# A change to a kernel

A Trainium2 kernel in raw Bass. Each change is traced through the code before it is run; then its result is given, and at the end why.

## The inputs

From the reference program:

~~~python
kernel_name = 'mk_xattn_ffn_d2_seqx_r4_0d2c97'
~~~

The reference program's inputs, by name, type and shape:

~~~text
x: float32 [4, 512, 256]
ctx_768: float32 [4, 1601, 192]
mask_BxS_bf1: bool [4, 512]
mask_BxS2_bf1: bool [4, 1601]
L0_xattn_Wq: float32 [256, 256]
L0_xattn_bq: float32 [256]
L0_xattn_Wk: float32 [192, 256]
L0_xattn_bk: float32 [256]
L0_xattn_Wv: float32 [192, 256]
L0_xattn_bv: float32 [256]
L0_xattn_Wo: float32 [256, 256]
L0_xattn_bo: float32 [256]
L0_ffn_Wg: float32 [256, 8]
L0_ffn_W11: float32 [8, 256, 512]
L0_ffn_W12: float32 [8, 256, 512]
L0_ffn_W2: float32 [8, 512, 256]
L1_xattn_Wq: float32 [256, 128]
L1_xattn_Wk: float32 [192, 128]
L1_xattn_Wv: float32 [192, 256]
L1_xattn_W_film_in: float32 [256, 512]
L1_xattn_b_film_in: float32 [512]
L1_xattn_W_film_out: float32 [256, 512]
L1_xattn_b_film_out: float32 [512]
L1_xattn_g_norm_in: float32 [256]
L1_xattn_b_norm_in: float32 [256]
L1_xattn_g_norm_out: float32 [256]
L1_xattn_b_norm_out: float32 [256]
L1_xattn_g_ffn: float32 [256]
L1_xattn_b_ffn: float32 [256]
L1_xattn_W1: float32 [256, 1024]
L1_xattn_b1: float32 [1024]
L1_xattn_W2: float32 [1024, 256]
L1_xattn_b2: float32 [256]
L1_xattn_log_dt: float32 [256]
L1_xattn_A_re: float32 [256, 64]
L1_xattn_A_im: float32 [256, 64]
L1_xattn_C_re: float32 [256, 64]
L1_xattn_C_im: float32 [256, 64]
L1_xattn_D_skip: float32 [256]
L1_xattn_mod_gate: float32 []
L1_ffn_Wq: float32 [16, 64, 256]
L1_ffn_Wk: float32 [16, 64, 256]
L1_ffn_Wv: float32 [8, 64, 256]
L1_ffn_Ws: float32 [16, 8, 256]
L1_ffn_Wd: float32 [16, 8, 256]
L1_ffn_Wo: float32 [8, 256, 64]
~~~

## The kernel

This version passes the check below. Parts that the changes do not touch are left out, as marked.

~~~python
from contextlib import ExitStack
import numpy as np
import concourse.bass as bass
from concourse import mybir
F32 = mybir.dt.float32
BF16 = mybir.dt.bfloat16
U8 = mybir.dt.uint8
I32 = mybir.dt.int32
ALU = mybir.AluOpType
ACT = mybir.ActivationFunctionType
AX = mybir.AxisListType
P = 128
NBATCH, SEQ, DIM = 4, 512, 256
QUARTER = 32
TILES = SEQ // P
DCH = DIM // P
# ... lines 17 to 38 left out
HID = 4 * DIM
HCH = HID // P
# ... lines 41 to 48 left out
def program(nc, a, dbg=None):
    ctx = ExitStack()
    with ctx:
        def sb(name, shape, dt=F32):
            return ctx.enter_context(nc.sbuf_tensor("sb_" + name, shape, dt))
        sems = []
        def sem(name):
            s = ctx.enter_context(nc.semaphore(name))
            sems.append(s)
            return s
        x = sb("x", [P, TILES, DIM])
        xt = sb("xt", [P, TILES, DIM])
        xn = sb("xn", [P, TILES, DIM])
# ... lines 62 to 76 left out
        norm_g = sb("norm_g", [P, 3, DIM])
        norm_b = sb("norm_b", [P, 3, DIM])
        b1 = sb("b1", [P, HCH])
        b2 = sb("b2", [P, DIM])
# ... lines 81 to 90 left out
        eps = sb("eps", [P, 1])
        quarter = sb("quarter", [P, 1])
        ln_stats = sb("ln_stats", [P, TILES, 6])
        ln_mv = sb("ln_mv", [P, TILES, 2])
        ln_std = sb("ln_std", [P, TILES])
        ln_rstd = sb("ln_rstd", [P, TILES])
# ... lines 97 to 119 left out
        ps = ctx.enter_context(nc.psum_tensor("ps", [P, 8, 512], F32))
# ... lines 121 to 133 left out
        assert o <= CTX_AT
# ... lines 135 to 140 left out
        assert o <= ARENA
# ... lines 142 to 150 left out
        assert o <= CTX_AT
# ... lines 152 to 174 left out
        assert o <= CTX_AT
# ... lines 176 to 179 left out
        NEG, SUM, WEIGHT = range(3)
# ... lines 181 to 185 left out
        assert o <= ARENA - 1024 - SEQ // P * 2 * SEQ
# ... lines 187 to 190 left out
        f_in = at(o, [TILES, 2 * DIM]); f_out = at(o + 2048, [TILES, 2 * DIM]); o += 4096
        spec = at(o, [FCH, DIM]); o += FCH * DIM
        ptmp = at(o, [2, 4, DIM]); o += 8 * DIM
        dtmp = at(o, [TILES, DIM]); o += TILES * DIM
        wf1 = at(o, [DCH, HID]); o += DCH * HID
        wf2 = at(o, [HCH, DIM]); o += HCH * DIM
        assert o <= ARENA - 1024 - 6656
        hid_end = HCH * SEQ
        hid = at(0, [HCH, SEQ])
# ... lines 200 to 206 left out
        assert o == ARENA
# ... lines 208 to 229 left out
        assert o <= CTX_AT, o
        o = ARENA - 1024 - 6656
        assert o <= AFTER_CTX
# ... lines 233 to 236 left out
        assert o <= ARENA - 1024 - 1024
# ... lines 238 to 249 left out
        assert o <= ARENA
# ... lines 251 to 262 left out
        def once(name):
            return ctx.enter_context(nc.semaphore(name))
        in_x, in_ctx = once("in_x"), once("in_ctx")
        in_var, in_dev, in_xn, in_step = once("in_var"), once("in_dev"), once("in_xn"), once("in_step")
        in_xT_done, in_xT_ready = once("in_xT_done"), once("in_xT_ready")
        in_k_done, in_k_read, in_k_rest, in_k_mid, in_k_parts = (once("in_k_" + n) for n in ("done", "read", "rest", "mid", "parts"))
# ... lines 269 to 274 stand in the diff
        pads_ready = sem("pads_ready")
        v_step = sem("v_step")
        ln_var = sem("ln_var")
        ln_dev = sem("ln_dev")
        xn_ready = sem("xn_ready")
        xT_done = sem("xT_done")
# ... lines 281 to 355 left out
        h_done = sem("h_done")
# ... lines 357 to 379 left out
        o2_done = sem("o2_done")
        z_ready = sem("z_ready")
        zT_done = sem("zT_done")
# ... lines 383 to 389 stand in the diff
        def _(sp):
            def const(dst, src):
                sp.dma_start(dst, src).then_inc(consts, 16)
                NLOADS.append(1)
            def bcast(dst, src):
                const(dst, src.partition_broadcast(P))
# ... lines 396 to 422 left out
            for i in range(3):
                bcast(norm_g[:, i, :], a["norm_g"][i])
                bcast(norm_b[:, i, :], a["norm_b"][i])
            const(b1[:, :], a["b1"])
            bcast(b2[:, :], a["b2"])
# ... lines 428 to 450 left out
            with sp.Fori(0, NBATCH) as b:
                sp.dma_start(x[:, :, :], a["x"][b].rearrange("(t p) d -> p t d", p=P)).then_inc(loaded, 16)
                sp.dma_start(tmask8[:, :], a["tmask"][b].rearrange("p t -> p t")).then_inc(loaded, 16)
                for g in range(4):
                    hs = slice(4 * g, 4 * g + 4)
                    rows = slice(4 * g * D0, (4 * g + 4) * D0)
                    for i, part in enumerate(SPLIT_K):
                        sp.dma_start(k_stack[i * D0:(i + 1) * D0, hs, :],
                                     k_spill[b, part, rows].rearrange("(h d) k -> d h k", d=D0)).then_inc(stacked[g], 16)
                    for i, part in enumerate(SPLIT_Q):
                        sp.dma_start(q_stack[i * D0:(i + 1) * D0, hs, :],
                                     q_spill[b, part, rows].rearrange("(h d) k -> d h k", d=D0)).then_inc(stacked[g], 16)
# ... lines 463 to 478 left out
                sp.dma_start(wf2[:, :, :], a["wf2"].rearrange("(c p) f -> p c f", p=P)).then_inc(ff_loaded, 16)
# ... lines 480 to 485 left out
                sp.dma_start(ctxT[:, :, :], a["ctxT"][b + 1].rearrange("(c p) k -> p c k", p=P)).then_inc(ctx_loaded, 16)
                for t in range(TILES):
                    sp.wait_ge(out_ready, t + 1)
# ... lines 489 to 501 stand in the diff
        def mix_values(eng, g, tmp, link):
            hs = slice(4 * g * D2, (4 * g + 4) * D2)
            shape = [P, TILES, 4, D2]
            def heads(v):
                return v.rearrange("p t (h d) -> p t h d", d=D2)
            for e in range(E2):
                src = proj_v[:, :, e * D2:(e + 1) * D2].unsqueeze(2).to_broadcast(shape)
                mix = t_b.rearrange("p (t h) e -> p t h e", h=H2)[:, :, 4 * g:4 * g + 4, e].unsqueeze(3).to_broadcast(shape)
                link(eng.tensor_tensor(heads(tmp if e else v2[:, :, hs]), src, mix, ALU.mult))
                if e:
                    link(eng.tensor_tensor(v2[:, :, hs], v2[:, :, hs], tmp, ALU.add))
# ... lines 513 to 515 left out
        def _(pool):
# ... lines 517 to 536 left out
            with pool.Fori(0, NBATCH) as b:
# ... lines 538 to 549 left out
                def add_head(n):
                    t, h = n // H1, n % H1
                    if h:
# ... lines 553 to 556 left out
                        G.tensor_tensor(mean, mean, probs1[:, n % 3, 0:GKEYS], ALU.add).then_inc(p1_added, 1)
# ... lines 558 to 572 left out
                def link(ins):
                    steps[0] += 1
                    ins.then_inc(p_step, 1)
                    pool.wait_ge(p_step, steps[0])
# ... lines 577 to 594 left out
        def _(act):
# ... lines 596 to 602 left out
            A(s_t[9], s_t[9], ACT.Sin, scale=RAD, bias=quarter[:, 0:1]).then_inc(setup_a, 1)
            A(s_t[10], s_t[10], ACT.Sin, scale=RAD).then_inc(setup_a, 1)
            act.wait_ge(setup_v, 4)
            A(s_y, s_y, ACT.Sin, scale=RAD, bias=phase[:, 1:2]).then_inc(setup_a, 1)
            A(s_x, s_x, ACT.Sin, scale=RAD, bias=phase[:, 0:1]).then_inc(setup_a, 1)
            act.wait_ge(setup_v, 5)
            kw = k_w.rearrange("p a b -> p (a b)")
            A(kw, kw, ACT.Sin, scale=RAD, bias=phase[:, 0:1]).then_inc(setup_a, 1)
# ... lines 611 to 617 left out
            def in_deviation(n):
                act.wait_ge(in_var, TILES * n)
                A(ln_std[:, :], ln_mv[:, :, 1], ACT.Sqrt, bias=eps[:, 0:1]).then_inc(in_dev, 1)
            in_deviation(1)
            with act.Fori(0, NBATCH) as b:
# ... lines 623 to 630 left out
                for g in range(DCH):
                    A(q_f[:, g, :], ps[:, 6 + g, :], ACT.Identity, bias=bq0[:, g:g + 1], scale=D0 ** -0.5)
                    ins = A(q_p[:, 0, g, :], ps[:, 6 + g, :], ACT.Identity, bias=bq0[:, g:g + 1], scale=D0 ** -0.5)
                ins.then_inc(in_q_read, 1)
                n = 0
                for g in range(DCH):
                    for c0, w in COLS:
                        act.wait_ge(in_k_done, DCH * len(COLS) * b + n + 2)
                        A(k_f[:, g, c0:c0 + w], ps[:, n % 4, 0:w], ACT.Identity, bias=bk0[:, g:g + 1])
                        ins = A(k_p[:, 0, g, c0:c0 + w], ps[:, n % 4, 0:w], ACT.Identity, bias=bk0[:, g:g + 1])
# ... lines 641 to 667 left out
                            A(o_part[:, (h - 1) % 2, :], ps[:, 4 + (h - 1) % 2, :], ACT.Copy).then_inc(o0_ready, 1)
                act.wait_ge(pv0_done, H0 * KCH)
                act.wait_ge(o0_turned, H0 - 2)
                A(o_part[:, (H0 - 1) % 2, :], ps[:, 4 + (H0 - 1) % 2, :], ACT.Copy).then_inc(o0_ready, 1)
# ... lines 672 to 679 stand in the diff
                    for c in range(DCH):
                        n_xT[0] += 1
                        act.wait_ge(xT_done, n_xT[0])
                        A(xnT[:, c, :], ps[:, 4 + c, :], ACT.Copy).then_inc(xT_ready, 1)
                with act.If(use_general != 0):
# ... lines 685 to 695 left out
                deviation()
# ... lines 697 to 704 left out
                deviation()
# ... lines 706 to 736 left out
                for n in range(TILES * H1):
# ... lines 738 to 742 left out
                    bias = stat1[:, n % 3, NEG:NEG + 1]
                    A(probs1[:, n % 3, 0:GKEYS], s_sb[n % 4][:, 0:GKEYS], ACT.Exp, bias=bias).then_inc(e1_ready, 1)
                    act.wait_ge(count_done, n + 1)
                    A(kept_by_col[0:1, :], ps[0:1, 7, 3 * P:4 * P], ACT.Copy, accum_out=kept[0:1, n:n + 1]).then_inc(count_ready, 1)
                    A(top_e[:, n % 2, :], top[:, n % 2, :], ACT.Exp, bias=bias,
# ... lines 748 to 751 left out
                        attn_turned(act, A, n // H1 - 1)
                    if n % H1 == 0 and n > H1:
                        context_out(n // H1 - 2)
                context_out(TILES - 2)
# ... lines 756 to 768 stand in the diff
                    A(proj_v[:, t, :], ps[:, t, :], ACT.Copy).then_inc(pv_ready, 1)
                act.wait_ge(g2_read, 1)
                A(sig_v, gate_v, ACT.Sigmoid).then_inc(sig_ready, 1)
# ... lines 772 to 780 left out
                for n in range(NG + 2):
# ... lines 782 to 787 left out
                    if n < NG:
# ... lines 789 to 792 left out
                        A(p2[:, n % 4, :], ps[:, S2_BANKS[n % 4], :], ACT.Exp, bias=nmax2[:, t, h:h + 1],
# ... lines 794 to 801 left out
        def _(pe):
            mm, tr = nc.tensor.matmul, nc.tensor.transpose
            pe.wait_ge(setup_v, 7)
            for g in range(DIM // 4):
                ins = mm(ps[:, g // 8, (g % 8) * 4 * LA:(g % 8 + 1) * 4 * LA], k_w[:, 4 * g:4 * g + 4, :].rearrange("p d b -> p (d b)"),
# ... lines 807 to 809 left out
            for j in range(FCH):
                for c in range(SEQ // P):
                    ins = mm(ps[:, 2 + j // 2, (j % 2) * DIM:(j % 2 + 1) * DIM], dft_s[:, c, j * P:(j + 1) * P], k_time[:, c, :],
# ... lines 813 to 818 left out
            def in_turn(n):
                pe.wait_ge(in_xn, TILES * n + 1)
                for c in range(DCH):
                    for t in range(TILES):
                        ins = tr(ps[:, 4 + c, t * P:(t + 1) * P], xn[:, t, c * P:(c + 1) * P], ident[:, :])
                    ins.then_inc(in_xT_done, 1)
            in_turn(1)
            with pe.Fori(0, NBATCH) as b:
                pe.wait_ge(in_xT_ready, DCH * b + DCH)
                for g in range(DCH):
                    for c in range(DCH):
                        ins = mm(ps[:, 6 + g, :], wq0[:, c, g * P:(g + 1) * P], xnT[:, c, :], start=(c == 0), stop=(c == DCH - 1))
# ... lines 831 to 833 left out
                for g in range(DCH):
                    if g:
                        pe.wait_ge(in_k_read, DCH * b + g)
                    for c0, w in COLS:
                        for c in range(CTXCH):
                            ins = mm(ps[:, n % 4, 0:w], wk0[:, c, g * P:(g + 1) * P], ctxT[:, c, c0:c0 + w],
# ... lines 840 to 844 left out
                for g in range(DCH):
                    for j in range(P // QUARTER):
                        ins = mm(ps[QUARTER * j:QUARTER * (j + 1), 6, :], head_sum_w[:, g, :], q_sq[:, g, :], start=(g == 0), stop=(g == DCH - 1))
                ins.then_inc(in_norms_done, 1)
                pe.wait_ge(in_squares, 2 * b + 2 + 1)
                for g in range(DCH):
                    for j, (c0, w) in enumerate(COLS):
                        ins = mm(ps[QUARTER * j:QUARTER * (j + 1), 7, 0:w], head_sum_w[:, g, :], k_sq[:, g, c0:c0 + w],
# ... lines 853 to 858 left out
            mm(ps[0:1, 7, 0:1], bounded[:, :], ones[:, :], start=True, stop=True).then_inc(bounds_done, 1)
            pe.wait_ge(path_known, 1)
            use_general = pe.value_load(general[0:1, 0:1], min_val=0, max_val=1)
            def attend_bounded():
                NCK = H0 * KCH
                def pair(m):
                    if m >= 2:
                        pe.wait_ge(pair_probs, m - 1)
                    for i in range(2):
# ... lines 868 to 871 left out
                        ins = mm(ps[:, 2 * (m % 2) + i, :], k_stack[0:NSPLIT, h, k * P:(k + 1) * P], q_stack[0:NSPLIT, h, :],
                                 start=True, stop=True)
                    ins.then_inc(pair_scores, 1)
                def group(g):
                    pe.wait_ge(pair_probs, 2 * g + 2)
                    for n in range(4 * g, 4 * g + 4):
# ... lines 878 to 881 left out
                        ins = mm(ps[32 * j:32 * j + 32, 4 + h % 2, :], v0[:, k, h * V0W:(h + 1) * V0W], probs0[:, n % 8, :],
                                 start=(k < 4), stop=(k >= KCH - 4))
                    ins.then_inc(group_values, 1)
                def turn(h):
                    pe.wait_ge(head_out, h + 1)
                    if h >= 2:
                        pe.wait_ge(attn0_ready, h - 1)
                    for t in range(TILES):
                        ins = mm(ps[:, 6 + h % 2, t * V0W:(t + 1) * V0W], o_part[:, h % 2, t * P:(t + 1) * P],
                                 fold[:, :], start=True, stop=True)
                    ins.then_inc(head_turned, 1)
# ... lines 893 to 895 left out
                for g in range(NCK // 4):
# ... lines 897 to 900 left out
                    if 4 * (g - 1) >= KCH * (turned + 1):
                        turn(turned)
                        turned += 1
                for h in range(turned, H0):
                    turn(h)
            def attend_general():
                for g in range(4):
                    pe.wait_ge(stacked[g], 32 * NSPLIT // D0)
                for n in range(H0 * TILES):
# ... lines 910 to 912 left out
                    for j, (c0, w) in enumerate(COLS):
                        ins = mm(ps[:, 4 * (n % 2) + j, 0:w], q_stack[0:NSPLIT, h, t * P:(t + 1) * P],
# ... lines 915 to 922 left out
                def value_product(n):
# ... lines 924 to 928 left out
                    mm(ps[32 * j:32 * j + 32, 4 + h % 2, :], v0[0:KW[k], k, h * V0W:(h + 1) * V0W], probs0[0:KW[k], n % 4, :],
                       start=(k < 4), stop=(k >= KCH - 4)).then_inc(pv0_done, 1)
                def turn_head(h):
# ... lines 932 to 934 left out
                    for t in range(TILES):
                        ins = mm(ps[:, 7, (h % 4) * P + t * V0W:(h % 4) * P + (t + 1) * V0W], o_part[:, h % 2, t * P:(t + 1) * P],
# ... lines 937 to 940 left out
                for n in range(NCK + LAG):
                    if n < NCK:
                        h, k = n // KCH, n % KCH
                        if k == 0:
                            if h >= 1:
                                pe.wait_ge(low_ready, h)
                            mm(ps[:, 6, :], max_rows[:, :], q_stack[:, h, :], start=True, stop=True).then_inc(low_done, 1)
                        if n >= 4:
                            pe.wait_ge(t0_clipped, n - 3)
                        mm(ps[0:KW[k], n % 4, :], k_stack[:, h, k * P:k * P + KW[k]], q_stack[:, h, :],
# ... lines 951 to 953 left out
                    if n >= LAG:
                        value_product(n - LAG)
                turn_head(H0 - 1)
# ... lines 957 to 967 stand in the diff
                    if k >= 4:
                        pe.wait_ge(v0_ready, k - 3)
                    for c in range(CTXCH):
                        ins = mm(ps[0:KW[k], k % 4, 0:DIM], ctxT[:, c, k * P:k * P + KW[k]], wv0[:, c, :],
# ... lines 972 to 979 left out
                turn(attn0)
                pe.wait_ge(xT_ready, n_xT[0])
                for t in range(TILES):
                    for c in range(DCH):
                        ins = mm(ps[:, t, 0:DIM], xnT[:, c, t * P:(t + 1) * P], wo0[:, c, :], start=(c == 0), stop=(c == DCH - 1))
                    ins.then_inc(y0_done, 1)
                for n in range(len(COLS) + KCH):
                    if n >= 2:
                        pe.wait_ge(c_ready, n - 1)
                    for c in range(CTXCH):
                        if n < len(COLS):
                            c0, w = COLS[n]
                            ins = mm(ps[:, 6 + n % 2, 0:w], wk1[:, c, :], ctxT[:, c, c0:c0 + w], start=(c == 0), stop=(c == CTXCH - 1))
                        else:
                            k = n - len(COLS)
# ... lines 995 to 1002 stand in the diff
                        ins = mm(ps[:, 7, t * NEXP:(t + 1) * NEXP], xnT[:, c, t * P:(t + 1) * P], wg[:, c, :],
                                 start=(c == 0), stop=(c == DCH - 1))
                ins.then_inc(gl_done, 1)
                pe.wait_ge(x1_ready, TILES)
                def expert_down(e):
                    for t in range(TILES):
# ... lines 1009 to 1012 left out
                        for i in range(ICH):
                            ins = mm(ps[:, 4 + m % 4, 0:DIM], fused[:, e % 2, i * SEQ + t * P:i * SEQ + (t + 1) * P], w2e[e % 2][:, i, :],
                                     start=(i == 0), stop=(i == ICH - 1))
                        ins.then_inc(down_done, 1)
                for e in range(NEXP):
                    pe.wait_ge(w_loaded[e % 2], 48 * (e // 2 + 1))
                    for i in range(ICH):
# ... lines 1020 to 1022 left out
                        for j, w in enumerate((w11, w12)):
                            for c in range(DCH):
                                ins = mm(ps[:, 2 * (n % 2) + j, :], w[e % 2][:, c, i * P:(i + 1) * P], xnT[:, c, :],
                                         start=(c == 0), stop=(c == DCH - 1))
                        ins.then_inc(gv_done, 1)
                        if i == 1 and e >= 1:
# ... lines 1029 to 1036 stand in the diff
                ins.then_inc(q1_done, 1)
                pe.wait_ge(c_ready, len(COLS) + KCH)
                pe.wait_ge(q1_ready, H1)
                def scores(n):
# ... lines 1041 to 1043 left out
                    for j, (c0, w) in enumerate(COLS):
                        mm(ps[:, j, 0:w], q1z[:, h, t * P:(t + 1) * P], kT1[:, c0:c0 + w], start=True, stop=False)
                        ins = mm(ps[:, j, 0:w], ones_row[:, :], mask_row[0:1, c0:c0 + w], start=False, stop=True)
                    ins.then_inc(s1_done, 1)
                def count(n):
# ... lines 1049 to 1051 left out
                    for i in range(KCH):
                        k = -i % KCH
                        ins = mm(ps[0:1, 7, 3 * P:3 * P + KW[k]], ones_col[:, :], kept01[:, n % 2, k * P:k * P + KW[k]],
# ... lines 1055 to 1065 left out
                def context(t, c):
                    pe.wait_ge(aT_ready, 4 * t + 4)
                    for k in range(KCH):
                        ins = mm(ps[:, 4, c * P:(c + 1) * P], v1[0:KW[k], k, c * P:(c + 1) * P], attnT[0:KW[k], k, :],
# ... lines 1070 to 1095 left out
                def film(i):
                    for t in range(TILES):
# ... lines 1098 to 1100 left out
                        for c in range(DCH):
                            ins = mm(ps[:, n % 4, :], c_tT[:, c, t * P:(t + 1) * P], film_w[:, i, c, :], start=(c == 0), stop=(c == DCH - 1))
# ... lines 1103 to 1106 left out
                for j in range(FCH // 2):
                    for half in range(2):
                        for c in range(SEQ // P):
                            ins = mm(ps[:, 4 + j, half * DIM:(half + 1) * DIM], dft[:, c, (half * (FCH // 2) + j) * P:(half * (FCH // 2) + j + 1) * P],
# ... lines 1111 to 1113 left out
                pe.wait_ge(spec_ready, FCH // 2)
                pe.wait_ge(idft_loaded, 16)
                pe.wait_ge(film_read, 2 * TILES)
                for t in range(TILES):
# ... lines 1118 to 1125 stand in the diff
                    if i >= 4:
                        pe.wait_ge(h_ready, i - 3)
                    for c in range(DCH):
                        ins = mm(ps[:, i % 4, :], wf1[:, c, i * P:(i + 1) * P], xnT[:, c, :], start=(c == 0), stop=(c == DCH - 1))
                    ins.then_inc(h_done, 1)
                pe.wait_ge(h_ready, HCH)
                for t in range(TILES):
# ... lines 1133 to 1140 stand in the diff
                    for j in range(2):
                        for c in range(DCH):
                            ins = mm(ps[:, 6 + j, t * P:(t + 1) * P], xnT[:, c, t * P:(t + 1) * P], wsd[:, c, j * P:(j + 1) * P],
                                     start=(c == 0), stop=(c == DCH - 1))
                ins.then_inc(g2_done, 1)
                for t in range(TILES):
                    for c in range(DCH):
                        ins = mm(ps[:, t, :], xnT[:, c, t * P:(t + 1) * P], wv2[:, c, :], start=(c == 0), stop=(c == DCH - 1))
                    ins.then_inc(pv_done, 1)
                pe.wait_ge(pv_ready, TILES)
                for i in range(H2):
# ... lines 1152 to 1154 left out
                    for c in range(DCH):
                        ins = mm(ps[:, i % 4, :], w[:, c, (i // 2) * P:(i // 2 + 1) * P], xnT[:, c, :], start=(c == 0), stop=(c == DCH - 1))
# ... lines 1157 to 1166 left out
                def value2(n):
# ... lines 1168 to 1175 left out
                    for j in range(TILES):
                        ins = mm(ps[:, 4 + h % 2, t * D2:(t + 1) * D2], pT2[:, n % 2, j * P:(j + 1) * P],
                                 v2[:, j, h * D2:(h + 1) * D2], start=(j == 0), stop=(j == TILES - 1))
                    ins.then_inc(o2_done, 1)
                for n in range(NG + 3):
                    if n < NG:
# ... lines 1182 to 1184 left out
                        mm(ps[:, S2_BANKS[n % 4], :], q2z[:, h, t * P:(t + 1) * P], kT2[:, h // 2, :], start=True, stop=True).then_inc(s2_done, 1)
# ... lines 1186 to 1189 left out
                for t in range(TILES + 1):
# ... lines 1191 to 1197 left out
                    if t >= 1:
# ... lines 1199 to 1202 left out
                        for c in range(TILES):
                            ins = mm(ps[:, 6 + m % 2, 0:DIM], zT[:, m % 2, c * P:(c + 1) * P], wo2[:, c, :], start=(c == 0), stop=(c == TILES - 1))
# ... lines 1205 to 1207 left out
        def _(dve):
# ... lines 1209 to 1211 left out
            def setup_program():
# ... lines 1213 to 1215 left out
                def link(ins):
                    own[0] += 1
                    ins.then_inc(chain, 1)
                    dve.wait_ge(chain, own[0])
                def done(n):
                    count[0] += 1
                    assert count[0] == n
                    dve.drain().then_inc(setup_v, 1)
                link(V.memset(eps[:, :], LN_EPS))
# ... lines 1225 to 1237 left out
                def whole_turns(out, u, ahead):
                    return V.tensor_scalar(out, u, ahead, MAGIC, ALU.add, ALU.add)
                def back(out, whole, u):
                    return V.scalar_tensor_tensor(out, whole, MAGIC, u, ALU.subtract, ALU.subtract)
# ... lines 1242 to 1266 left out
                link(V.tensor_scalar(er, er, -1.0, None, ALU.add))
# ... lines 1268 to 1270 left out
                link(V.tensor_tensor(den, den, t0, ALU.add))
                link(V.reciprocal(den, den))
                def cmul(out, p, q, r, s, sign):
                    V.tensor_tensor(t0, p, q, ALU.mult)
                    link(V.tensor_tensor(t1, r, s, ALU.mult))
                    link(V.tensor_tensor(out, t0, t1, ALU.add if sign > 0 else ALU.subtract))
# ... lines 1277 to 1289 left out
                link(V.tensor_tensor(s_x, s_x, s_y, ALU.add))
# ... lines 1291 to 1320 left out
            def in_tokens(n):
                dve.wait_ge(in_x, 16 * n)
                dve.wait_ge(in_xT_done, DCH * (n - 1) + 1)
                for t in range(TILES):
                    V.bn_stats(ln_stats[:, t, :], x[:, t, :])
                dve.drain()
                for t in range(TILES):
                    V.bn_aggr(ln_mv[:, t, :], ln_stats[:, t, :]).then_inc(in_var, 1)
                dve.wait_ge(in_dev, n)
                V.reciprocal(ln_rstd[:, :], ln_std[:, :])
                dve.drain()
                for t in range(TILES):
                    V.tensor_scalar(xn[:, t, :], x[:, t, :], ln_mv[:, t, 0:1], ln_rstd[:, t:t + 1], ALU.subtract, ALU.mult).then_inc(in_xn, 1)
            def prepare(b):
                steps = [0]
                def link(ins):
                    steps[0] += 1
                    ins.then_inc(in_step, 1)
                    dve.wait_ge(in_step, IN_STEPS * b + steps[0])
# ... lines 1340 to 1342 left out
                link(V.tensor_tensor(q_r, q_f, q_p[:, 0], ALU.subtract))
                link(V.tensor_copy(q_p[:, 1], q_r))
                V.tensor_tensor(q_p[:, 2], q_r, q_p[:, 1], ALU.subtract).then_inc(in_q_parts, 1)
                for g in range(DCH):
                    dve.wait_ge(in_k_read, DCH * b + g + 1)
                    V.tensor_tensor(k_r[:, g, :], k_f[:, g, :], k_p[:, 0, g, 0:GKEYS], ALU.subtract).then_inc(in_k_rest, 1)
# ... lines 1349 to 1351 left out
                    V.tensor_tensor(k_p[:, 2, g, 0:GKEYS], k_r[:, g, :], k_p[:, 1, g, 0:GKEYS], ALU.subtract).then_inc(in_k_parts, 1)
# ... lines 1353 to 1362 left out
                assert steps[0] == IN_STEPS
# ... lines 1364 to 1378 left out
            def head_rows(h, out, turned, link):
# ... lines 1380 to 1382 left out
                link(V.reciprocal(r, o4[:, :, D0]))
# ... lines 1384 to 1386 left out
                def link(ins):
                    steps[0] += 1
                    ins.then_inc(head_step, 1)
                    dve.wait_ge(head_step, steps[0])
# ... lines 1391 to 1398 left out
            def attend_general():
                steps = [0]
                def link(ins):
                    steps[0] += 1
                    ins.then_inc(general_step, 1)
                    dve.wait_ge(general_step, steps[0])
# ... lines 1405 to 1418 left out
                link(V.tensor_tensor(nm_r[0:H0, :], nm_f[0:H0, :], nm_p[0:H0, 0, :], ALU.subtract))
                link(V.tensor_copy(nm_p[0:H0, 1, :], nm_r[0:H0, :]))
                V.tensor_tensor(nm_p[0:H0, 2, :], nm_r[0:H0, :], nm_p[0:H0, 1, :], ALU.subtract).then_inc(nmax_parts, 1)
                for h in range(H0):
                    dve.wait_ge(low_done, h + 1)
                    V.tensor_scalar(low[:, h % 2, :], ps[:, 6, :], -CLAMP, None, ALU.add).then_inc(low_ready, 1)
# ... lines 1425 to 1432 left out
                                               ALU.min, ALU.max).then_inc(t0_clipped, 1)
                        if h >= 1 and k == 11:
                            head_rows(h - 1, ps[:, 7, (h - 1) % 4 * P:((h - 1) % 4 + 1) * P], o0_turned, link)
# ... lines 1436 to 1453 stand in the diff
                        if event:
# ... lines 1455 to 1460 stand in the diff
                    n = vals.shape[1]
                    first = prio[:, :].unsqueeze(1).to_broadcast([P, n, NEXP])
                    for k, oh in enumerate((oh1, oh2)):
                        src = vals if k == 0 else tmp
                        link(V.tensor_reduce(m, src, AX.X, ALU.max))
                        link(V.tensor_tensor(oh, src, per(m, NEXP), ALU.is_equal))
# ... lines 1467 to 1469 left out
                        if k == 0:
                            link(V.scalar_tensor_tensor(tmp, oh, DROPPED, vals, ALU.mult, ALU.add))
                dve.wait_ge(v0_pads, 5)
                for k in range(KCH):
                    dve.wait_ge(v0_done, k + 1)
                    w = KW[k]
                    V.tensor_tensor(v0[0:w, k, :].rearrange("p (h w) -> p h w", w=V0W)[:, :, 0:D0],
                                    ps[0:w, k % 4, 0:DIM].rearrange("p (h d) -> p h d", d=D0),
                                    bv0[0:w, :].rearrange("p (h d) -> p h d", d=D0), ALU.add).then_inc(v0_ready, 1)
# ... lines 1479 to 1485 left out
                for t in range(TILES):
                    dve.wait_ge(y0_done, t + 1)
                    link(V.tensor_tensor(x[:, t, :], x[:, t, :], ps[:, t, 0:DIM], ALU.add))
                    V.tensor_tensor(x[:, t, :], x[:, t, :], bo0[:, :], ALU.add).then_inc(x1_ready, 1)
                dve.wait_ge(x1_ready, TILES)
                layernorm(xn, x, True)
# ... lines 1492 to 1494 left out
                V.tensor_tensor(g_tmp[4], gl, per(g_red[0], NEXP), ALU.subtract).then_inc(gl_ready, 1)
                top2(gl, g_red[1], g_tmp[0], g_tmp[1], g_tmp[2])
                dve.wait_ge(g_exp, 1)
                link(V.tensor_reduce(g_red[2], g_tmp[5], AX.X, ALU.add))
                link(V.reciprocal(g_red[2], g_red[2]))
                link(V.tensor_tensor(g_tmp[5], g_tmp[5], per(g_red[2], NEXP), ALU.mult))
                link(V.tensor_tensor(g_tmp[0], g_tmp[0], g_tmp[1], ALU.add))
                link(V.tensor_tensor(g_w, g_tmp[0], g_tmp[5], ALU.mult))
                link(V.tensor_reduce(g_red[3], g_w, AX.X, ALU.add))
                link(V.tensor_scalar(g_red[3], g_red[3], 1e-8, None, ALU.add))
                link(V.reciprocal(g_red[3], g_red[3]))
                link(V.tensor_tensor(g_w, g_w, per(g_red[3], NEXP), ALU.mult))
                def expert_sum(e):
                    for t in range(TILES):
# ... lines 1509 to 1512 left out
                        V.scalar_tensor_tensor(x[:, t, :], ps[:, 4 + m % 4, 0:DIM], g_w[:, t, e:e + 1], x[:, t, :],
                                               ALU.mult, ALU.add).then_inc(down_read, 1)
# ... lines 1515 to 1526 left out
                layernorm(xt, x, True)
                def settle(n):
# ... lines 1529 to 1534 left out
                    with dve.If(undecided != 0):
                        dve.wait_ge(e1_ready, n + 1)
                        dve.wait_ge(sum1_ready, n + 1)
                        for r in range(TOPK // 8):
                            eight = top[:, n % 2, 8 * r:8 * r + 8]
                            src = s if r == 0 else cut
                            V.max(eight, src)
                            dve.drain()
                            V.match_replace(cut, eight, src, DROPPED)
# ... lines 1544 to 1548 left out
                def weight(n):
                    st = stat1[:, n % 3]
                    dve.wait_ge(sum1_ready, n + 1)
                    link(V.reciprocal(st[:, WEIGHT:WEIGHT + 1], st[:, SUM:SUM + 1]))
# ... lines 1553 to 1555 left out
                V.tensor_scalar(mask_row[0:1, :], mask8[0:1, :], MASKED, MASKED, ALU.mult, ALU.subtract).then_inc(mask_ready, 1)
# ... lines 1557 to 1601 left out
                V.tensor_tensor(mean, mean, s_cut[:, 0:GKEYS], ALU.add).then_inc(p1_added, 1)
                dve.wait_ge(p1_added, TILES * (H1 - 1))
                layernorm(xn, xt, False)
                link(V.tensor_tensor(xn[:, :, :], xn[:, :, :], rows(norm_g[:, 0, :]), ALU.mult))
                link(V.tensor_tensor(xn[:, :, :], xn[:, :, :], rows(norm_b[:, 0, :]), ALU.add))
                dve.wait_ge(ctx_half, DCH * TILES)
                dve.wait_ge(aT_ready, 4 * TILES)
                for t in range(TILES):
                    dve.wait_ge(film_done, t + 1)
                    V.tensor_tensor(f_in[:, t, :], ps[:, t, :], film_b[:, 0, :], ALU.add).then_inc(film_read, 1)
                    dve.wait_ge(film_read, t + 1)
                    link(V.scalar_tensor_tensor(u[:, t, :], f_in[:, t, 0:DIM], 1.0, xn[:, t, :], ALU.add, ALU.mult))
                    V.tensor_tensor(u[:, t, :], u[:, t, :], f_in[:, t, DIM:], ALU.add).then_inc(u_ready, 1)
                dve.wait_ge(u_ready, TILES)
                link(V.tensor_tensor(dtmp[:, :, :], u[:, :, :], rows(d_skip[:, :]), ALU.mult))
                half = FCH // 2
                for j in range(half):
# ... lines 1619 to 1627 left out
                    link(V.tensor_tensor(spec[:, j, :], p4[:, 0, :], p4[:, 1, :], ALU.subtract))
                    V.tensor_tensor(spec[:, half + j, :], p4[:, 2, :], p4[:, 3, :], ALU.add).then_inc(spec_ready, 1)
                for t in range(TILES):
                    n = TILES + t
# ... lines 1632 to 1656 stand in the diff
                V.tensor_copy(gate_o, ps[:, 7, :].rearrange("p (n e) -> p n e", e=E2)).then_inc(g2_read, 1)
                dve.wait_ge(g2_read, 2)
                top2(gate_v, t_m, t_oh1, t_oh2, t_a)
                link(V.tensor_tensor(t_oh1, t_oh1, t_oh2, ALU.add))
                dve.wait_ge(sig_ready, 1)
# ... lines 1662 to 1667 left out
                link(V.tensor_tensor(t_oh1, t_oh1, t_oh2, ALU.add))
                gates_o = t_oh1.rearrange("p (t h) e -> p t h e", h=H2)
                shape = [P, TILES, E2, D2]
                def head_sum(h):
                    dve.wait_ge(p2_ready, TILES * (h + 1))
                    link(V.reciprocal(rs2[:, :, h], sums2[:, :, h]))
                    link(V.tensor_tensor(gates_o[:, :, h, :], gates_o[:, :, h, :], per(rs2[:, :, h], E2), ALU.mult))
                    dve.wait_ge(o2_done, TILES * (h + 1))
                    src = ps[:, 4 + h % 2, 0:TILES * D2].rearrange("p (t d) -> p t d", d=D2).unsqueeze(2).to_broadcast(shape)
# ... lines 1677 to 1679 left out
                    dst = z_tmp if h else z
                    V.tensor_tensor(dst.rearrange("p t (e d) -> p t e d", d=D2), src, gate, ALU.mult).then_inc(gated, 1)
                def head_add(h):
                    dve.wait_ge(gated, h + 1)
                    if 0 < h < H2 - 1:
                        V.tensor_tensor(z, z, z_tmp, ALU.add).then_inc(z_added, 1)
                    if h == H2 - 1:
                        dve.wait_ge(z_added, H2 - 2)
                        for t in range(TILES):
                            V.tensor_tensor(z[:, t, :], z[:, t, :], z_tmp[:, t, :], ALU.add).then_inc(z_ready, 1)
# ... lines 1690 to 1701 left out
                for t in range(TILES):
                    dve.wait_ge(r_done, t + 1)
                    V.tensor_tensor(x[:, t, :], x[:, t, :], ps[:, 6 + t % 2, 0:DIM], ALU.add).then_inc(out_ready, 1)
                end_of_batch(dve, b)
def layout(inp):
# ... lines 1707 to 1715 left out
    def rows(w):
        return np.concatenate([w, np.zeros((CTXCH * P - DCTX,) + w.shape[1:], f)])
# ... lines 1718 to 1727 left out
    return {
        "x": np.concatenate([g["x"], np.zeros((1, SEQ, DIM), f)]),
        "ctxT": np.stack([rows(c.T) for c in g["ctx_768"]] + [np.zeros((CTXCH * P, GKEYS), f)]),
        "tmask": np.ascontiguousarray(g["mask_BxS_bf1"].view(np.uint8).reshape(NBATCH, TILES, P).transpose(0, 2, 1)),
        "vmask": np.ascontiguousarray(g["mask_BxS2_bf1"]).view(np.uint8),
        "wq0": g["L0_xattn_Wq"], "wk0": rows(g["L0_xattn_Wk"]), "wv0": rows(g["L0_xattn_Wv"]), "wo0": g["L0_xattn_Wo"],
        "bq0": columns(g["L0_xattn_bq"]), "bk0": columns(g["L0_xattn_bk"]), "bv0": g["L0_xattn_bv"], "bo0": g["L0_xattn_bo"],
        "wg": g["L0_ffn_Wg"], "w11": g["L0_ffn_W11"], "w12": g["L0_ffn_W12"], "w2e": g["L0_ffn_W2"],
        "wq1": g["L1_xattn_Wq"], "wk1": rows(g["L1_xattn_Wk"]), "wv1": rows(g["L1_xattn_Wv"]),
        "film_w": np.stack([g["L1_xattn_W_film_in"], g["L1_xattn_W_film_out"]]),
        "film_b": np.stack([g["L1_xattn_b_film_in"], g["L1_xattn_b_film_out"]]),
        "norm_g": np.stack([g["L1_xattn_g_norm_in"], g["L1_xattn_g_ffn"], g["L1_xattn_g_norm_out"]]),
        "norm_b": np.stack([g["L1_xattn_b_norm_in"], g["L1_xattn_b_ffn"], g["L1_xattn_b_norm_out"]]),
        "wf1": g["L1_xattn_W1"], "b1": columns(g["L1_xattn_b1"]), "wf2": g["L1_xattn_W2"], "b2": g["L1_xattn_b2"],
# ... lines 1742 to 1764 left out
~~~

## The check

Each version is built for the chip and then run in the instruction-level simulator with its race detector on. The run must end, and the outputs must be finite and agree with the reference within bounds. A version can fail by a data race, a semaphore race, a deadlock, NaN or inf, wrong values, a read of memory that it has not written, or a refusal by the build. The simulator fills memory that was never written with NaN and refuses most reads of bytes that still belong to an earlier tile. The race detector takes semaphore waits and drains, with what follows from them, as order. Queue order serves between TensorE's matmuls and transposes, except in the row-tile case below; on another engine it does not order a compute instruction's write after an earlier compute instruction's read, whatever the distance. It also counts as data races, when nothing orders them, two engines on one PSUM bank and 32-partition quadrant, reads included; two matmuls from different row tiles of one tiling mode into one bank and quadrant; and two Pool instructions in which different Q7 cores both read or both write the same 16 partitions, the cores being counted from each operand's start partition. A wait on an engine's compute instruction covers its earlier compute instructions. Most reads of SBUF or PSUM bytes last written under another tensor's name are refused, padding included.

## Change 1, to the kernel above

~~~diff
--- before.py
+++ after.py
@@ -269,6 +269,7 @@
         in_q_done, in_q_read, in_q_parts = once("in_q_done"), once("in_q_read"), once("in_q_parts")
         in_squares, in_norms_done, in_norms_read = once("in_squares"), once("in_norms_done"), once("in_norms_read")
         in_spilled_k, in_spilled_q = once("in_spilled_k"), once("in_spilled_q")
+        stored = once("stored")
         ctx_loaded = once("ctx_loaded")
         bounds_ready, bounds_done, path_known = once("bounds_ready"), once("bounds_done"), once("path_known")
         loaded = sem("loaded")
@@ -383,7 +384,7 @@
         zT_ready = sem("zT_ready")
         r_done = sem("r_done")
         out_ready = sem("out_ready")
-        stored = sem("stored")
+        assert [s.num for s in sems] == list(range(sems[0].num, sems[-1].num + 1))
         NLOADS = []
         block = ctx.enter_context(nc.Block())
         @block.sync
@@ -489,13 +490,12 @@
                     sp.dma_start(a["out"][b].rearrange("(t p) d -> p t d", p=P)[:, t, :], x[:, t, :]).then_inc(stored, 16)
                 if dbg is not None:
                     pass
-                sp.wait_ge(stored, 16 * TILES)
                 sp.wait_ge(ctx_loaded, 16 * b + 32)
                 sp.wait_ge(engine_ended, 4 * b + 4)
                 sp.sem_inc(batch_closed, 1)
-                for s in sems:
-                    sp.sem_clear(s)
+                sp.sem_clear(range(sems[0].num, sems[-1].num + 1))
                 sp.sem_inc(batch_opened, 1)
+                sp.wait_ge(stored, 16 * TILES * (b + 1))
         def end_of_batch(eng, b):
             eng.drain().then_inc(engine_ended, 1)
             eng.wait_ge(batch_opened, b + 1)
@@ -672,8 +672,13 @@
             with act.Fori(0, NBATCH) as b:
                 n_ln = [0]
                 n_xT = [0]
-                def deviation():
+                def deviation(by_tile=False):
                     n_ln[0] += 1
+                    if by_tile:
+                        for t in range(TILES):
+                            act.wait_ge(ln_var, TILES * (n_ln[0] - 1) + t + 1)
+                            A(ln_std[:, t:t + 1], ln_mv[:, t, 1:2], ACT.Sqrt, bias=eps[:, 0:1]).then_inc(ln_dev, 1)
+                        return
                     act.wait_ge(ln_var, TILES * n_ln[0])
                     A(ln_std[:, :], ln_mv[:, :, 1], ACT.Sqrt, bias=eps[:, 0:1]).then_inc(ln_dev, 1)
                 def turned():
@@ -756,13 +761,13 @@
                 attn_turned(act, A, TILES - 1)
                 context_out(TILES - 1)
                 deviation()
-                deviation()
+                deviation(by_tile=True)
                 turned()
                 for i in range(HCH):
                     act.wait_ge(h_done, i + 1)
                     A(hid[:, i, :], ps[:, i % 4, :], ACT.Gelu, bias=b1[:, i:i + 1]).then_inc(h_ready, 1)
-                deviation()
-                deviation()
+                deviation(by_tile=True)
+                deviation(by_tile=True)
                 turned()
                 for t in range(TILES):
                     act.wait_ge(pv_done, t + 1)
@@ -957,11 +962,14 @@
             with pe.Fori(0, NBATCH) as b:
                 n_xT = [0]
                 n_src = [0]
-                def turn(src):
-                    for c in range(DCH):
-                        for t in range(TILES):
+                def turn(src, ready=None):
+                    for t in range(TILES):
+                        if ready is not None:
+                            pe.wait_ge(xn_ready, ready * TILES + t + 1)
+                        for c in range(DCH):
                             ins = tr(ps[:, 4 + c, t * P:(t + 1) * P], src[:, t, c * P:(c + 1) * P], ident[:, :])
-                        ins.then_inc(xT_done, 1)
+                            if t == TILES - 1:
+                                ins.then_inc(xT_done, 1)
                     n_xT[0] += DCH
                 pe.wait_ge(ctx_loaded, 16 * b + 16)
                 for k in range(KCH):
@@ -995,8 +1003,7 @@
                             ins = mm(ps[0:KW[k], 6 + n % 2, 0:DIM], ctxT[:, c, k * P:k * P + KW[k]], wv1[:, c, :],
                                      start=(c == 0), stop=(c == CTXCH - 1))
                     ins.then_inc(c_done, 1)
-                pe.wait_ge(xn_ready, 1 * TILES)
-                turn(xn)
+                turn(xn, 0)
                 pe.wait_ge(xT_ready, n_xT[0])
                 for t in range(TILES):
                     for c in range(DCH):
@@ -1029,8 +1036,7 @@
                             expert_down(e - 1)
                 expert_down(NEXP - 1)
                 pe.wait_ge(down_read, NEXP * TILES)
-                pe.wait_ge(xn_ready, 2 * TILES)
-                turn(xt)
+                turn(xt, 1)
                 pe.wait_ge(xT_ready, n_xT[0])
                 for c in range(DCH):
                     ins = mm(ps[:, 6, :], wq1[:, c, :], xnT[:, c, :], start=(c == 0), stop=(c == DCH - 1))
@@ -1118,8 +1124,7 @@
                     for j in range(FCH):
                         ins = mm(ps[:, t, 0:DIM], idft[:, j, t * P:(t + 1) * P], spec[:, j, :], start=(j == 0), stop=(j == FCH - 1))
                     ins.then_inc(y1_done, 1)
-                pe.wait_ge(xn_ready, 3 * TILES)
-                turn(xn)
+                turn(xn, 2)
                 pe.wait_ge(xT_ready, n_xT[0])
                 pe.wait_ge(ff_loaded, 32)
                 for i in range(HCH):
@@ -1133,8 +1138,7 @@
                     for i in range(HCH):
                         ins = mm(ps[:, 4 + t, 0:DIM], hid[:, i, t * P:(t + 1) * P], wf2[:, i, :], start=(i == 0), stop=(i == HCH - 1))
                     ins.then_inc(f_done, 1)
-                pe.wait_ge(xn_ready, 4 * TILES)
-                turn(xn)
+                turn(xn, 3)
                 pe.wait_ge(xT_ready, n_xT[0])
                 pe.wait_ge(w2_loaded, 16 * 5)
                 for t in range(TILES):
@@ -1436,18 +1440,19 @@
                 head_rows(H0 - 1, ps[:, 7, (H0 - 1) % 4 * P:((H0 - 1) % 4 + 1) * P], o0_turned, link)
             with dve.Fori(0, NBATCH) as b:
                 steps = [0]
-                n_ln = [0]
+                n_ln = [0, 0]
                 def link(ins):
                     steps[0] += 1
                     ins.then_inc(v_step, 1)
                     dve.wait_ge(v_step, steps[0])
                 def layernorm(dst, src, event):
                     n_ln[0] += 1
+                    n_ln[1] += 1
                     for t in range(TILES):
                         link(V.bn_stats(ln_stats[:, t, :], src[:, t, :]))
                     for t in range(TILES):
                         V.bn_aggr(ln_mv[:, t, :], ln_stats[:, t, :]).then_inc(ln_var, 1)
-                    dve.wait_ge(ln_dev, n_ln[0])
+                    dve.wait_ge(ln_dev, n_ln[1])
                     link(V.reciprocal(ln_rstd[:, :], ln_std[:, :]))
                     for t in range(TILES):
                         ins = V.tensor_scalar(dst[:, t, :], src[:, t, :], ln_mv[:, t, 0:1], ln_rstd[:, t:t + 1], ALU.subtract, ALU.mult)
@@ -1455,6 +1460,15 @@
                             ins.then_inc(xn_ready, 1)
                         else:
                             link(ins)
+                def normalise(dst, src, t):
+                    link(V.bn_stats(ln_stats[:, t, :], src[:, t, :]))
+                    V.bn_aggr(ln_mv[:, t, :], ln_stats[:, t, :]).then_inc(ln_var, 1)
+                    if t == 0:
+                        n_ln[0] += 1
+                    n_ln[1] += 1
+                    dve.wait_ge(ln_dev, n_ln[1])
+                    link(V.reciprocal(ln_rstd[:, t:t + 1], ln_std[:, t:t + 1]))
+                    return V.tensor_scalar(dst[:, t, :], src[:, t, :], ln_mv[:, t, 0:1], ln_rstd[:, t:t + 1], ALU.subtract, ALU.mult)
                 def rows(v):
                     return v.unsqueeze(1).to_broadcast([P, TILES, DIM])
                 def top2(vals, m, oh1, oh2, tmp):
@@ -1632,25 +1646,25 @@
                     dve.wait_ge(film_done, n + 1)
                     V.tensor_tensor(f_out[:, t, :], ps[:, n % 4, :], film_b[:, 1, :], ALU.add).then_inc(film_read, 1)
                 dve.wait_ge(film_read, 2 * TILES)
+                link(V.tensor_tensor(xt[:, :, :], xt[:, :, :], f_out[:, :, DIM:], ALU.add))
                 for t in range(TILES):
                     dve.wait_ge(y1_done, t + 1)
                     link(V.tensor_tensor(dtmp[:, t, :], dtmp[:, t, :], ps[:, t, 0:DIM], ALU.add))
                     link(V.scalar_tensor_tensor(dtmp[:, t, :], f_out[:, t, 0:DIM], 1.0, dtmp[:, t, :], ALU.add, ALU.mult))
-                    link(V.tensor_tensor(dtmp[:, t, :], dtmp[:, t, :], f_out[:, t, DIM:], ALU.add))
                     link(V.tensor_tensor(xt[:, t, :], xt[:, t, :], dtmp[:, t, :], ALU.add))
-                layernorm(xn, xt, False)
-                link(V.tensor_tensor(xn[:, :, :], xn[:, :, :], rows(norm_g[:, 1, :]), ALU.mult))
-                for t in range(TILES):
+                    link(normalise(xn, xt, t))
+                    link(V.tensor_tensor(xn[:, t, :], xn[:, t, :], norm_g[:, 1, :], ALU.mult))
                     V.tensor_tensor(xn[:, t, :], xn[:, t, :], norm_b[:, 1, :], ALU.add).then_inc(xn_ready, 1)
+                V.tensor_tensor(x[:, :, :], x[:, :, :], rows(norm_b[:, 2, :]), ALU.add)
+                link(V.tensor_tensor(xt[:, :, :], xt[:, :, :], rows(b2[:, :]), ALU.add))
+                dve.wait_ge(xn_ready, 3 * TILES)
+                dve.wait_ge(h_done, 1)
                 for t in range(TILES):
                     dve.wait_ge(f_done, t + 1)
                     link(V.tensor_tensor(xt[:, t, :], xt[:, t, :], ps[:, 4 + t, 0:DIM], ALU.add))
-                    link(V.tensor_tensor(xt[:, t, :], xt[:, t, :], b2[:, :], ALU.add))
-                dve.wait_ge(xn_ready, 3 * TILES)
-                layernorm(xn, xt, False)
-                link(V.tensor_tensor(xn[:, :, :], xn[:, :, :], rows(norm_g[:, 2, :]), ALU.mult))
-                link(V.tensor_tensor(xn[:, :, :], xn[:, :, :], rows(norm_b[:, 2, :]), ALU.add))
-                link(V.tensor_tensor(x[:, :, :], x[:, :, :], xn[:, :, :], ALU.add))
+                    link(normalise(xn, xt, t))
+                    link(V.tensor_tensor(xn[:, t, :], xn[:, t, :], norm_g[:, 2, :], ALU.mult))
+                    link(V.tensor_tensor(x[:, t, :], x[:, t, :], xn[:, t, :], ALU.add))
                 layernorm(xn, x, True)
                 dve.wait_ge(g2_done, 1)
                 V.tensor_copy(gate_v, ps[:, 6, :].rearrange("p (n e) -> p n e", e=E2)).then_inc(g2_read, 1)
~~~

### Trace

1. Hunks in order.
 - `stored` moves from `sem` to `once`, so it is no longer in `sems`.
 - An assert that the numbers in `sems` are contiguous is added.
 - In sp's batch tail the wait on `stored` moves behind `batch_opened` and counts `16 * TILES * (b + 1)`. The clears become one range clear.
 - ACT's `deviation` gains `by_tile`: four Sqrt instructions on single columns of `ln_std`, each with an `ln_dev` increment.
 - Of ACT's printed calls, the last three become `by_tile=True`.
 - PE's `turn` takes `ready`, loops tiles outside and chunks inside (banks 4 and 5), and waits `xn_ready` per tile. Four call sites lose their own wait.
 - DVE: `n_ln` gets a second count used for the `ln_dev` wait, and `normalise` is new.
 - The tail from `film_read` to the final `layernorm(xn, x, True)` is rewritten over `xt`, `dtmp`, `xn`, `x`, `ps` banks 0-3 and 4-7.

2. `stored`. The output DMAs add 16 each, 64 per batch. Batch 0 waits 64, batch 1 waits 128, batch 3 waits 256, with no clear between, which agrees with `once`. Could the next batch overwrite `x` while the stores read it? `batch_opened` now comes first, but the load `sp.dma_start(x[:, :, :], a["x"][b]...)` sits at the head of sp's loop, behind `sp.wait_ge(stored, 16 * TILES * (b + 1))`. The consumers' waits on `loaded` are in lines left out. The load that fills `x` is ordered on sp itself.

3. Range clear. `sems[0]` to `sems[-1]` must not contain a `once` semaphore. The printed `once` calls come before `loaded = sem("loaded")`, and `stored` was moved up among them. Some declarations are left out; the added assert would stop the build if the range had a gap. The clear comes after `engine_ended` reaches `4 * b + 4`, where each engine has drained. Nothing printed breaks it.

4. `turn`. For `turn(xn, 0)` the waits are `xn_ready` >= 1, 2, 3, 4; for `turn(xt, 1)` 5 to 8; for 2, 9 to 12; for 3, 13 to 16. The producers are `layernorm(xn, x, True)` (4), `layernorm(xt, x, True)` (8), the four `norm_b[:, 1, :]` adds (12), and the last `layernorm(xn, x, True)` (16). `layernorm(xn, xt, False)` adds none. The counts meet. `xT_done` is incremented at t = 3 for c = 0 and for c = 1. At c = 0 all four transposes into bank 4 are issued earlier, and matmuls complete in program order by the Trainium skill's tensor engine page, so ACT's first copy of bank 4 is covered. ACT then reads bank 4 while PE's last transpose writes bank 5, a different bank.

5. Does `turn(xn, 2)`, started at tile 0, collide with DVE? DVE at that time reads `ps[:, t, 0:DIM]`, banks 0 to 3, while the transposes go to banks 4 and 5. The reads of 4 and 5 for `spec` precede `spec_ready`, for which PE waits. The `i % 4` matmuls into banks 0-3 come after `xT_ready`, hence after `xn_ready` 12, hence after the last bank 3 read. Closed.

6. Does the second `normalise` overwrite `xn` under PE's transposes? `dve.wait_ge(h_done, 1)` follows `xT_ready`, which follows all eight transposes. Closed by that line.

7. DVE's own order in the rewritten tail. `V.tensor_tensor(x..., norm_b[:, 2])` is unlinked, but the linked `xt` add behind it waits on a later DVE instruction, which covers the earlier one. The `xn_ready` wait of 12 covers the `norm_b[:, 1]` writes. `normalise` links `bn_stats` before `bn_aggr`; `bn_aggr` reaches `tensor_scalar` through `ln_var`, ACT and `ln_dev`; the reciprocal is linked. The algebra: adding f_out's shift to `xt` early, `b2` early, and `norm_b[2]` to `x` early leaves the same sums.

8. Pair up the normalisations. DVE: (1) `layernorm(xn, x, True)`, (2) `layernorm(xt, x, True)`, (3) `layernorm(xn, xt, False)`, (4) `normalise` for t = 0..3 before the FFN, (5) `normalise` for t = 0..3 after it, (6) `layernorm(xn, x, True)`. ACT's printed calls: `deviation()` after the general branch, one more, then `deviation()`, `deviation(by_tile=True)`, and after the Gelu loop two more `deviation(by_tile=True)`. That is six, so call 6 is by tile while DVE's item 6 is whole.

9. Counts of `ln_dev`. DVE's `n_ln[1]`: 1, 2, 3 for the first three; 4 to 7 for item 4; 8 to 11 for item 5; `layernorm` adds one, so item 6 waits `ln_dev` >= 12. ACT: calls 1 to 3 give 1, 2, 3; call 4 gives 4 to 7; call 5 gives 8 to 11; call 6 gives 12, 13, 14, 15, one per column.

10. Run `ln_var` as well. In call 6, `n_ln[0]` is 6 on ACT, so the waits are 21, 22, 23, 24. DVE's increments up to item 5 total 20, and item 6 issues four `bn_aggr` giving 21 to 24. No deadlock there. At 21 ACT writes `ln_std[:, 0:1]` and raises `ln_dev` to 12. DVE, past its four `bn_aggr`, leaves `dve.wait_ge(ln_dev, n_ln[1])` and issues `V.reciprocal(ln_rstd[:, :], ln_std[:, :])`, which reads columns 0 to 3.

11. Is there another line ordering columns 1 to 3? ACT's writes of them raise `ln_dev` to 13, 14, 15. DVE does nothing on `ln_dev` but the wait for 12, and the following link waits on DVE's own `v_step`. So ACT's Sqrt into `ln_std[:, 1:2]`, `[:, 2:3]`, `[:, 3:4]` and DVE's read of those columns are ordered by nothing. Stale values would be the deviations of item 5, finite. The hazard exists in batch 0 on every schedule, since the detector goes by waits.

12. Does this also hang? DVE's wait of 12 is met and `xn_ready` goes to 16, so the rest proceeds. Items 4 and 5 are sound: each tile's wait of 4 + t or 8 + t matches the column that its reciprocal reads.

13. Weighing. The build has one open point, the assert over numbers partly in lines left out, and the author's move of `stored` fits it. The fault met first is the final layer norm in batch 0: a wait for one `ln_dev` increment where ACT makes four, and a whole-row reciprocal over `ln_std`. The forecast is a data race on `ln_std` between ScalarE and VectorE; wrong values would come only behind it.

Verdict before the run: it fails with a data race (chance of passing: 4 in 100).

### Result

The version failed with a data race.

~~~text
RaceCondition: Single-core race (core 0)
READ(sb_ln_std) without proper synchronization with prior op WRITE(sb_ln_std) which is Activation instruction #397, but this READ is only synchronized with Activation instructions through #396.
Prior Instruction I-1975 : ACT Activation wait:S[ln_var]>=22 out=[dt.float32@sb_ln_std_set+1:[[4, 128], [1, 1]]] in=[dt.float32@sb_ln_mv_set+3:[[8, 128], [1, 1]], dt.float32@sb_eps_set:[[1, 128], [1, 1]], 1, 0] func=ActivationFunctionType.Sqrt  update:S[ln_dev]++1
Current Instruction I-10086 : DVE Reciprocal wait:S[ln_dev]>=12 out=[dt.float32@sb_ln_rstd_set:[[4, 128], [1, 4]]] in=[dt.float32@sb_ln_std_set:[[4, 128], [1, 4]]]  update:S[v_step]++1
~~~

## Trying a fix

Steps 10 and 11 found it: I-1975, Activation #397, is call 6's Sqrt into column 1 (`ln_var` 22), while Reciprocal I-10086 waits `ln_dev` 12, which only covers #396. The last DVE norm must follow by tile, since ACT and `turn(xn, 3)` already do.

~~~diff
--- before.py
+++ after.py
@@ -1666,5 +1666,6 @@
                     link(V.tensor_tensor(xn[:, t, :], xn[:, t, :], norm_g[:, 2, :], ALU.mult))
                     link(V.tensor_tensor(x[:, t, :], x[:, t, :], xn[:, t, :], ALU.add))
-                layernorm(xn, x, True)
+                for t in range(TILES):
+                    normalise(xn, x, t).then_inc(xn_ready, 1)
                 dve.wait_ge(g2_done, 1)
                 V.tensor_copy(gate_v, ps[:, 6, :].rearrange("p (n e) -> p n e", e=E2)).then_inc(g2_read, 1)
~~~

Tile t now waits `ln_dev` 12 + t and its reciprocal reads only column t, matching call 6, whose `ln_var` waits 21 to 24 get one `bn_aggr` each. `xn_ready` still reaches 16, and both `x` and `xn` are settled by the linked adds before. The three extra `v_step` links go through `link`, so that count agrees. What remains is the unseen batch boundary: the late `stored` wait and the range clear, which look sound in the printed lines. Chance of passing: 86 in 100.

The patched version passed the check.

The pass confirms the per-tile pairing in the simulator; the patched version was not run on a chip. It cures the fault and keeps the whole change, but DVE no longer issues all four `bn_aggr` before its first `ln_dev` wait. "must follow by tile" is too strong: a last ACT `deviation()` would also match the whole `layernorm`, at 12.

## Why change 1 failed

The rule comes from the check: waits, with what follows from them, are order, so a wait for one increment of four covers the first write alone. Before the change, one whole-row Sqrt gave one increment, which covered every column. A chip would likely be harmed (not run): the Trainium skill's big-picture page says engines run in parallel and synchronise only through semaphores, so stale deviations may be read.

The trace in hindsight. The deciding steps 8 to 11 hold: their pairing and counts agree with the message. Step 5 rested partly on left-out lines for the reads behind `spec_ready`, step 2 on those for the waits on `loaded`, and step 3 on the left-out semaphore declarations. The patched version leaves all three places as they were, so its pass speaks for them in the simulator. No second fault showed.

To carry over. When one side of a semaphore handshake is split by tile, pair every producer call with its consumer in order, and check that the count awaited covers every column the consumer reads.
